# Edge-counting phase: one-hot operands merged into one two-slot ring, with merged semaphores, window index and range loads

A Trainium2 kernel in raw Bass, reviewed for correctness before it was run.

## The reference

~~~python
import numpy as np
import jax
import jax.numpy as jnp
def _softmax(x, axis=-1):
    return jax.nn.softmax(x, axis=axis)
def _gelu(x):
    return jax.nn.gelu(x, approximate=True)
def _silu(x):
    return jax.nn.silu(x)
def _sigmoid(x):
    return jax.nn.sigmoid(x)
def _layernorm(x, axis=-1, eps=1e-05):
    m = jnp.mean(x, axis=axis, keepdims=True)
    v = jnp.var(x, axis=axis, keepdims=True)
    return (x - m) / jnp.sqrt(v + eps)
def _scatter_add(tgt, idx, src, axis=0):
    return tgt.at[idx].add(src)
def _segment_sum(src, seg, n):
    return jax.ops.segment_sum(src, seg, n)
kernel_name = 'mk_gnn_resnorm_d2_gnn_r16_efde8f'
def setup_inputs(seed: int=0):
    np.random.seed(seed)
    _w = jnp.asarray
    def _rec_inputs():
        import jax
        import jax.numpy as jnp
        _gk = jax.random.key(seed)
        x = -6.415e-05 + 1 * jax.random.normal(jax.random.fold_in(_gk, 1), (625, 1024), jnp.float32)
        src = jax.random.randint(jax.random.fold_in(_gk, 2), (20000,), 0, 625, jnp.int32)
        dst = jax.random.randint(jax.random.fold_in(_gk, 3), (20000,), 0, 625, jnp.int32)
        _o = jnp.argsort(dst, stable=True)
        src = src[_o]
        dst = dst[_o]
        edge_type_8 = jax.random.randint(jax.random.fold_in(_gk, 13), (20000,), 0, 8, jnp.int32)
        return (x, src, dst, edge_type_8)
    x, src, dst, edge_type_8 = _rec_inputs()
    def _L0_gnn_setup():
        import jax, jax.numpy as jnp
        import numpy as np
        NEG_SLOPE = 0.1
        EPS = 1e-05
        key = jax.random.key(seed)
        k1, k2, k3, k4, k5 = jax.random.split(key, 5)
        N, E, DIN, DOUT = (625, 10000, 1024, 1024)
        x = jax.random.normal(k1, (N, DIN), dtype=jnp.float32)
        W = jax.random.normal(k2, (DIN, DOUT), dtype=jnp.float32) * 0.02
        a = jax.random.normal(k3, (1, 2 * DOUT), dtype=jnp.float32) * 0.02
        src = jax.random.randint(k4, (E,), 0, N, dtype=jnp.int64)
        dst = jax.random.randint(k5, (E,), 0, N, dtype=jnp.int64)
        return {'x': x, 'W': W, 'a': a, 'src': src, 'dst': dst}
    _L0_gnn_all = _L0_gnn_setup()
    _L0_gnn_in = {k: v for k, v in _L0_gnn_all.items() if k in ('W', 'a')}
    del _L0_gnn_all
    def _L1_gnn_setup():
        import jax, jax.numpy as jnp
        import numpy as np
        N, D, R, E = (625, 1024, 8, 5000)
        def _rgcn(x, edge_index, edge_type, weight, root, bias):
            src, dst = (edge_index[0], edge_index[1])
            msgs = x[src]
            out = x @ root + bias
            n = x.shape[0]
            for r in range(weight.shape[0]):
                mask = (edge_type == r).astype(x.dtype)
                sums = jax.ops.segment_sum(msgs * mask[:, None], dst, num_segments=n)
                cnt = jax.ops.segment_sum(mask, dst, num_segments=n)
                mean = sums / jnp.maximum(cnt, 1.0)[:, None]
                out = out + mean @ weight[r]
            return out
        key = jax.random.key(seed)
        ks = jax.random.split(key, 8)
        s = 1.0 / np.sqrt(D)
        x = jax.random.normal(ks[0], (N, D), dtype=jnp.float32)
        edge_index = jax.random.randint(ks[1], (2, E), 0, N, dtype=jnp.int64)
        edge_type = jax.random.randint(ks[2], (E,), 0, R, dtype=jnp.int64)
        weight = jax.random.normal(ks[3], (R, D, D), dtype=jnp.float32) * s
        root = jax.random.normal(ks[4], (D, D), dtype=jnp.float32) * s
        bias = jnp.zeros((D,), dtype=jnp.float32)
        w_gate = jax.random.normal(ks[5], (2 * D, D), dtype=jnp.float32) * (1.0 / np.sqrt(2 * D))
        b_gate = jnp.zeros((D,), dtype=jnp.float32)
        return {'x': x, 'edge_index': edge_index, 'edge_type': edge_type, 'weight': weight, 'root': root, 'bias': bias, 'w_gate': w_gate, 'b_gate': b_gate}
    _L1_gnn_all = _L1_gnn_setup()
    _L1_gnn_in = {k: v for k, v in _L1_gnn_all.items() if k in ('weight', 'root', 'bias', 'w_gate', 'b_gate')}
    del _L1_gnn_all
    return {'x': x, 'src': src, 'dst': dst, 'edge_type_8': edge_type_8, 'L0_gnn_W': _L0_gnn_in['W'], 'L0_gnn_a': _L0_gnn_in['a'], 'L1_gnn_weight': _L1_gnn_in['weight'], 'L1_gnn_root': _L1_gnn_in['root'], 'L1_gnn_bias': _L1_gnn_in['bias'], 'L1_gnn_w_gate': _L1_gnn_in['w_gate'], 'L1_gnn_b_gate': _L1_gnn_in['b_gate']}
def reference(x, src, dst, edge_type_8, L0_gnn_W, L0_gnn_a, L1_gnn_weight, L1_gnn_root, L1_gnn_bias, L1_gnn_w_gate, L1_gnn_b_gate):
    import jax
    import jax.numpy as jnp
    def _L0_gnn_ref(x, W, a, src, dst):
        import jax, jax.numpy as jnp
        import numpy as np
        NEG_SLOPE = 0.1
        EPS = 1e-05
        N = x.shape[0]
        d = W.shape[1]
        h = x @ W
        a_l, a_r = (a[0, :d], a[0, d:])
        al = h @ a_l
        ar = h @ a_r
        e = jnp.exp(-jax.nn.leaky_relu(al[src] + ar[dst], negative_slope=NEG_SLOPE))
        rowsum = jax.ops.segment_sum(e, src, num_segments=N)
        h_prime = jax.ops.segment_sum(e[:, None] * h[dst], src, num_segments=N)
        h_prime = h_prime / (rowsum[:, None] + EPS)
        return jax.nn.elu(h_prime)
    def _L1_gnn_ref(x, edge_index, edge_type, weight, root, bias, w_gate, b_gate):
        import jax, jax.numpy as jnp
        import numpy as np
        N, D, R, E = (625, 1024, 8, 5000)
        def _rgcn(x, edge_index, edge_type, weight, root, bias):
            src, dst = (edge_index[0], edge_index[1])
            msgs = x[src]
            out = x @ root + bias
            n = x.shape[0]
            for r in range(weight.shape[0]):
                mask = (edge_type == r).astype(x.dtype)
                sums = jax.ops.segment_sum(msgs * mask[:, None], dst, num_segments=n)
                cnt = jax.ops.segment_sum(mask, dst, num_segments=n)
                mean = sums / jnp.maximum(cnt, 1.0)[:, None]
                out = out + mean @ weight[r]
            return out
        u = _rgcn(x, edge_index, edge_type, weight, root, bias)
        z = jnp.concatenate([u, x], axis=1) @ w_gate + b_gate
        h = jnp.tanh(u) * z + x * (1.0 - z)
        return h
    edge_index = jnp.stack([src, dst])
    x = _layernorm(x + _L0_gnn_ref(x, L0_gnn_W, L0_gnn_a, src, dst), axis=-1)
    x = _layernorm(x + _L1_gnn_ref(x, edge_index, edge_type_8, L1_gnn_weight, L1_gnn_root, L1_gnn_bias, L1_gnn_w_gate, L1_gnn_b_gate), axis=-1)
    return x
_drawn_inputs = setup_inputs
def setup_inputs(seed=0):
    import zlib
    import numpy as np
    out = dict(_drawn_inputs(seed))
    spreads = {'L1_gnn_bias': (0.0, 0.1), 'L1_gnn_b_gate': (0.0, 0.1)}
    factors = {}
    for name, (base, spread) in spreads.items():
        noise = np.random.default_rng([zlib.crc32(name.encode()), seed]).standard_normal(out[name].shape)
        drawn = base * np.exp(spread * noise) if base else spread * noise
        out[name] = jnp.asarray(drawn.astype(out[name].dtype))
    for name, factor in factors.items():
        out[name] = (out[name] * factor).astype(out[name].dtype)
    return out
~~~

## The kernel before

This version passed the check below.

Parts that the change does not touch are left out, as marked.

~~~python
import concourse.bass as bass
from concourse import mybir
from contextlib import ExitStack
def gat_rgcn_kernel(nc, dst_cols, src_cols, type_cols, dst_units, xT, x, weights, a, bias, b_gate, counts_dram, out):
    f32 = mybir.dt.float32
    f32r = mybir.dt.float32r
    bf16 = mybir.dt.bfloat16
    f16 = mybir.dt.float16
    i32 = mybir.dt.int32
    i16 = mybir.dt.int16
    ALU = mybir.AluOpType
    ACT = mybir.ActivationFunctionType
    X = mybir.AxisListType.X
    ds = bass.ds
    N, D = x.shape
    P = 128
    KT = D // P
    NT = -(-N // P)
    NP = NT * P
    H2 = D // 2
    R = counts_dram.shape[0]
    EPS = 1e-5
    SLOPE = 0.1
    FLT_MAX = 3.4028234e38
    TILES = dst_cols.shape[1]
    DEPTH = 3
    PAIR = 2
    UNITS = dst_units.shape[0]
    WIN = P // R
    WINDOWS = NP // WIN
    HALF_W = WINDOWS // 2
    SUM_W = 5
    SPLIT = 320
    NE = N + N % 2
    NCOL = [(0, SPLIT), (SPLIT, NE - SPLIT)]
    RING = 4
    STEPS = R + 1
    ITEMS = 2 + 2 * KT
    GB = 3
    MEANS = 2 * KT
    def rows(t):
        return P if t < NT - 1 else N - P * (NT - 1)
    ctx = ExitStack()
    with ctx:
        def sem(name):
            return ctx.enter_context(nc.semaphore(name))
        def sb(name, shape, dt, where=ctx):
            return where.enter_context(nc.sbuf_tensor(name, shape, dt))
        M_hi = [sb("M_hi0", [P, KT, NP], f32r)]
        M_lo = [sb("M_lo0", [P, KT, NP], f32r)]
        w_raw = [sb(f"w_raw{b}", [P, H2], f32) for b in range(RING)]
        w_hi = [sb(f"w_hi{b}", [P, H2], f32r) for b in range(RING)]
        w_lo = [sb(f"w_lo{b}", [P, H2], f32r) for b in range(RING)]
        ident = sb("ident", [P, P], f32)
        ones = sb("ones", [P, P], f32)
        ones_r = sb("ones_r", [P, P], f32r)
        eps_col = sb("eps_col", [P, 1], f32)
        alr = sb("alr", [P, 2 * NT], f32)
        rowsum = sb("rowsum", [P, NT], f32)
        mv = sb("mv", [P, NT, 2], f32)
        rstd = sb("rstd", [P, NT], f32)
        stats = sb("stats", [P, 2, 2, 6], f32)
        with ExitStack() as counting:
            sb("under_M_lo1", [P, KT, NP], f32, counting)
            src_f = sb("src_f", [P, TILES], f32, counting)
            q_f = sb("q_f", [P, TILES], f32, counting)
            lohi_row = sb("lohi_row", [1, 2 * WINDOWS], i32, counting)
            win_base = sb("win_base", [P, WINDOWS], f32, counting)
            iota_node = sb("iota_node", [P, NP], f16, counting)
            zeros = sb("zeros", [P, P], bf16, counting)
            hot_src = sb("hot_src", [P, PAIR, DEPTH * NP], bf16, counting)
            hot_q = sb("hot_q", [P, PAIR, DEPTH * P], bf16, counting)
            with ExitStack() as setup:
                ints = sb("ints", [P, 3, TILES], i32, setup)
                iota_i = sb("iota_i", [P, NP], i32, setup)
                part_col = sb("part_col", [P, 1], f32, setup)
                win_edge = sb("win_edge", [P, 2], f32, setup)
                lohi = sb("lohi", [WINDOWS, 4], f32, setup)
            win_sb = [sb(f"win_sb{b}", [P, NP], f32, counting) for b in range(2)]
        M1 = sb("M1", [P, 2, KT, NP], f32r)
        M_lo.append(M1[:, 0, :, :])
        M_hi.append(M1[:, 1, :, :])
        h_parts = M1[:, :, :, :].rearrange("p s a b -> p s (a b)").rearrange("p s (l t n) -> p (s l) t n", l=2, t=NT)
        def h_part(low, half, t, p=P):
            return h_parts[0:p, ds(2 * half + low, 1), t, :].rearrange("p o n -> p (o n)")
        with ExitStack() as early:
            counts = sb("counts", [P, NT, R, NP], i16, early)
            counts_all = sb("counts_all", [P, NT, NP], f32, early)
            count_f = sb("count_f", [P, NT, SUM_W * WIN], f32, early)
            count_sum = sb("count_sum", [P, NT, SUM_W * WIN], f32, early)
            with ExitStack() as setup:
                type_f = sb("type_f", [P, TILES], f32, setup)
                units_i = sb("units_i", [UNITS, PAIR * P], i32, setup)
                unit_mm = sb("unit_mm", [UNITS, 2], f32, setup)
                unit_diag = sb("unit_diag", [UNITS, 2, UNITS + 1], f32, setup)
                iota_up = sb("iota_up", [P, UNITS], f32, setup)
                iota_down = sb("iota_down", [P, UNITS], f32, setup)
                reach = sb("reach", [WINDOWS, 2, UNITS], f32, setup)
            diag = sb("diag", [P, NT, P], f32, early)
            junk = sb("junk", [P, 2, H2], f32, early)
            dots = sb("dots", [P, 4 * NT], f32, early)
            a_bc = sb("a_bc", [P, 2 * D], f32, early)
            with ExitStack() as first:
                xT_raw = sb("xT_raw", [P, KT, N], f32, first)
            att = sb("att", [P, NT, NP], f32, early)
        with ExitStack() as late:
            x1_hi = sb("x1_hi", [P, NT, D], f32r, late)
# ... lines 108 to 114 left out
            with ExitStack() as agg:
                C_hi = sb("C_hi", [P, NT, NP], f32r, agg)
                inv = sb("inv", [P, NE], f32, agg)
                mt = [sb(f"mt{b}", [P, SPLIT], f32, agg) for b in range(4)]
                c16 = sb("c16", [P, NT, NP], i16, agg)
            with ExitStack() as final:
                xf = sb("xf", [P, NT, D], f32, final)
                zt = [sb(f"zt{b}", [P, H2], f32, final) for b in range(2)]
        ps = ctx.enter_context(nc.psum_tensor("ps", [P, 8 * H2], f32))
        def bank(b, p=P, c0=0, c=H2):
            return ps[0:p, b * H2 + c0:b * H2 + c0 + c]
        def pair(b, p=P):
            return ps[0:p, 2 * b * H2:2 * (b + 1) * H2]
        edges_here = sem("edges_here")
        xT_here = [sem(f"xT_here{k}") for k in range(KT)]
        a_here = sem("a_here")
        bias_here = sem("bias_here")
        x_here = sem("x_here")
        raw_here = [sem(f"raw_here{b}") for b in range(RING)]
        w_hi_done = sem("w_hi_done")
        w_lo_done = sem("w_lo_done")
        w_used = sem("w_used")
        pool_consts = sem("pool_consts")
        pool_step = sem("pool_step")
        dve_step = sem("dve_step")
        act_step = sem("act_step")
        consts_done = sem("consts_done")
        units_diag_done = sem("units_diag_done")
        units_bcast = sem("units_bcast")
        lohi_done = sem("lohi_done")
        lohi_turned = sem("lohi_turned")
        row_done = sem("row_done")
        built = [sem(f"built{s}") for s in range(PAIR)]
        slot_free = [sem(f"slot_free{s}") for s in range(PAIR)]
        window_counted = sem("window_counted")
        window_copied = sem("window_copied")
        turned = sem("turned")
        turned_read = sem("turned_read")
        flushed = sem("flushed")
        summed = sem("summed")
        xT_hi_done = sem("xT_hi_done")
        xT_lo_done = sem("xT_lo_done")
        u_ready = sem("u_ready")
        u_drained = sem("u_drained")
        h_hi_done = sem("h_hi_done")
        diag_done = sem("diag_done")
        ar_bcast = sem("ar_bcast")
        sum_done = sem("sum_done")
        leaky_done = sem("leaky_done")
        exp_done = sem("exp_done")
        att_done = sem("att_done")
        attT_ready = sem("attT_ready")
# ... lines 167 to 201 left out
        SEG_W = 0
        SEG_U = 2
        SEG_G = SEG_U + 2 * STEPS
        SEGS = SEG_G + 4
        BANKS_G = NT * (SEG_G)
        def chunk_rows(n, k):
            if n < SEG_G:
                return (n // 2) * D + k * P, (n % 2) * H2
            m = n - SEG_G
            return (STEPS + 1 + (1 - m % 2)) * D + k * P, (m // 2) * H2
        def closes(n):
            return not isinstance(n, int) or n < SEG_G or n % 2 == 1
        def used_before(n):
            if not isinstance(n, int) or n < SEG_G:
                return n * (KT - 1)
            return SEG_G * (KT - 1) + (n - SEG_G) * KT - (n - SEG_G) // 2
        def filled(n):
            if not isinstance(n, int) or n < SEG_G:
                return n * NT + NT
            return BANKS_G + NT * ((n - SEG_G) // 2 + 1)
        def items(v):
            return [divmod(i, NT) for i in range(v * KT * NT // HALF_W, (v + 1) * KT * NT // HALF_W)]
        def chunk_ends(v):
            return [k for k, t in items(v) if t == NT - 1]
        block = ctx.enter_context(nc.Block())
        @block.sync
        def _(sp):
            def load_chunk(n, k, at=None, first=False):
                if not first:
                    sp.wait_ge(w_lo_done, 8 * n + k - RING + 1)
                r0, c0 = at or chunk_rows(n, k)
                sp.dma_start(w_raw[k % RING][:, :], weights[ds(r0, P), c0:c0 + H2]).then_inc(raw_here[k % RING], 16)
            def load_ahead(n, last=False):
                for k in range(KT):
                    if k < KT - RING:
                        load_chunk(n, k + RING)
                    elif not last:
                        load_chunk(n + 1, k + RING - KT)
            sp.dma_start(ints[:, 0, :], dst_cols).then_inc(edges_here, 16)
            sp.dma_start(ints[:, 1, :], src_cols).then_inc(edges_here, 16)
            sp.dma_start(ints[:, 2, :], type_cols).then_inc(edges_here, 16)
            sp.dma_start(units_i[:, :], dst_units).then_inc(edges_here, 16)
            for k in range(KT):
# ... lines 245 to 249 left out
            load_ahead(1)
            sp.wait_ge(turned_read, 2 * WINDOWS + 1)
            for m in range(NT):
                sp.dma_start(counts_dram[:, m, :, :].rearrange("r p n -> p r n"), counts[:, m, :, :]).then_inc(flushed, 16)
# ... lines 254 to 260 left out
            def step_loads(i, last):
                for h in range(2):
                    n = 2 * i + SEG_U + h
                    for k in range(KT - RING):
                        load_chunk(n, k + RING, at=((i + 1) * D + (k + RING) * P, h * H2))
                    for k in range(RING):
                        load_chunk(n + 1, k, at=((i + 1 + h) * D + k * P, (1 - h) * H2))
                if not last:
                    sp.wait_ge(C_ready, i + 1)
                    sp.dma_start(c16[:, :, :], counts_dram[ds(i + 1, 1), :, :, :].rearrange("o m p n -> p (o m) n"))\
                      .then_inc(c16_here, 16)
            with sp.Fori(0, R // 2 - 1) as j:
# ... lines 273 to 279 left out
                sp.wait_ge(y2_done, t + 1)
                sp.dma_start(out[t * P:t * P + rows(t), :], u[0:rows(t), t, :]).then_inc(out_done, 16)
            sp.wait_ge(out_done, 16 * NT)
        @block.gpsimd
        def _(pool):
            steps = [0]
            def step(ins):
                steps[0] += 1
                ins.then_inc(pool_step, 1)
                pool.wait_ge(pool_step, steps[0])
            pool.sem_inc(m_lo_done, 4)
            pool.iota(iota_i[:, :], pattern=[[1, NP]], base=0, channel_multiplier=0).then_inc(pool_consts, 1)
            pool.iota(part_col[:, :], pattern=[[0, 1]], base=0, channel_multiplier=1,
                      allow_small_or_imprecise_dtypes=True).then_inc(pool_consts, 1)
            pool.iota(iota_up[:, :], pattern=[[1, UNITS]], base=1, channel_multiplier=0,
                      allow_small_or_imprecise_dtypes=True).then_inc(pool_consts, 1)
            pool.iota(iota_down[:, :], pattern=[[-1, UNITS]], base=1000, channel_multiplier=0,
                      allow_small_or_imprecise_dtypes=True).then_inc(pool_consts, 1)
            pool.iota(win_base[:, :], pattern=[[P, WINDOWS]], base=0, channel_multiplier=0,
                      allow_small_or_imprecise_dtypes=True).then_inc(pool_consts, 1)
            def split_chunk(n, k):
                pool.wait_ge(w_hi_done, 8 * n + k + 1)
                pool.tensor_tensor(w_lo[k % RING][:, :], w_raw[k % RING][:, :], w_hi[k % RING][:, :].bitcast(f32),
                                   ALU.subtract).then_inc(w_lo_done, 1)
            def split_ahead(n, last=False):
                for k in range(KT):
                    if k < KT - RING:
                        split_chunk(n, k + RING)
                    elif not last:
                        split_chunk(n + 1, k + RING - KT)
            def add_relations(half, v):
                pool.wait_ge(turned_read, 2 * (HALF_W * half + v + 1) + 1)
                cols = ds((HALF_W * half + v + 1 - SUM_W) * WIN, SUM_W * WIN)
                n = [(v + 1) // SUM_W * 2 * R - 2 * R]
                def ordered(ins):
                    n[0] += 1
                    ins.then_inc(summed, 1)
                    pool.wait_ge(summed, (HALF_W // SUM_W * 2 * R) * half + n[0])
                ordered(pool.tensor_copy(count_sum[:, :, :], counts[:, :, 0, cols]))
                for r in range(1, R):
                    ordered(pool.tensor_copy(count_f[:, :, :], counts[:, :, r, cols]))
                    ordered(pool.tensor_tensor(count_sum[:, :, :], count_sum[:, :, :], count_f[:, :, :], ALU.add))
                ordered(pool.tensor_copy(counts_all[:, :, cols], count_sum[:, :, :]))
            for k in range(KT):
                if k < RING:
                    split_chunk(0, k)
                pool.wait_ge(xT_hi_done, k + 1)
                pool.tensor_tensor(M_lo[0][:, k, 0:N], xT_raw[:, k, :], M_hi[0][:, k, 0:N].bitcast(f32),
                                   ALU.subtract).then_inc(xT_lo_done, 1)
            with pool.Fori(0, 2) as half:
                for v in range(HALF_W):
                    for k in chunk_ends(v):
                        split_chunk(half + (k + RING) // KT, (k + RING) % KT)
                    if v % SUM_W == SUM_W - 1:
                        add_relations(half, v)
            for t in range(NT):
                pool.wait_ge(x1_hi_done, t + 1)
                pool.tensor_tensor(x1_lo[0:rows(t), t, :], u[0:rows(t), t, :], x1_hi[0:rows(t), t, :].bitcast(f32),
                                   ALU.subtract).then_inc(x1_lo_done, 1)
            def means(i, odd, half):
                for e in range(half * MEANS // 2, (half + 1) * MEANS // 2):
                    c0, cn = NCOL[e % 2]
                    pool.wait_ge(m_hi_done, MEANS * i + e + 1)
                    pool.tensor_tensor(M_lo[1 - odd][:, e // 2, c0:c0 + cn], mt[e % 4][:, 0:cn],
                                       M_hi[1 - odd][:, e // 2, c0:c0 + cn].bitcast(f32), ALU.subtract)\
                        .then_inc(m_lo_done, 1)
            def step_work(i, odd):
                for half in range(2):
                    split_ahead(2 * i + SEG_U + half)
                    means(i, odd, half)
            with pool.Fori(0, R // 2) as j:
                for s in range(2):
                    step_work(2 * j + s, s)
# ... lines 353 to 355 left out
            for t in range(NT):
                r = slice(0, rows(t))
                if t == 0:
                    pool.wait_ge(g_drained, 3 + ITEMS * R)
                pool.tensor_tensor(xf[r, t, :], x1_hi[r, t, :].bitcast(f32), x1_lo[r, t, :].bitcast(f32), ALU.add)\
                    .then_inc(xf_done, 1)
            split_ahead(SEG_G + 1)
            for t in range(NT):
                r = slice(0, rows(t))
                pool.wait_ge(tanh_done, t + 1)
                pool.wait_ge(xf_done, t + 1)
                pool.tensor_tensor(u[r, t, :], u[r, t, :], xf[r, t, :], ALU.subtract).then_inc(d_done, 1)
            split_ahead(SEG_G + 2)
            split_ahead(SEG_G + 3, last=True)
        @block.scalar
        def _(act):
# ... lines 372 to 399 left out
            with act.Fori(0, 2) as half:
# ... lines 401 to 413 left out
                for t in range(NT):
                    act.wait_ge(u_ready, NT * half + t + 1)
                    nc.scalar.copy(h_part(0, half, t, rows(t)), bank(t, rows(t))).then_inc(h_hi_done, 1)
            act.wait_ge(ar_bcast, 1)
            act.wait_ge(diag_done, 1)
# ... lines 419 to 459 left out
            for t in range(NT):
                for kh in range(2):
                    it = 2 * t + kh
                    act.wait_ge(uT_ready, it + 1)
                    nc.scalar.copy(M_hi[0][:, 4 * kh:4 * kh + 4, t * P:t * P + rows(t)],
                                   bank(5 + it % GB).rearrange("p (k n) -> p k n", k=4)[:, :, 0:rows(t)])\
                      .then_inc(uT_hi_done, 1)
            split_ahead(SEG_G + 1)
# ... lines 468 to 476 left out
        def _(dve):
# ... lines 478 to 482 left out
            v = nc.vector
            dve.sem_inc(u_drained, NT)
            dve.sem_inc(g_drained, 3)
            v.memset(ones[:, :], 1.0)
            v.memset(zeros[:, :], 0.0)
# ... lines 488 to 492 left out
            dve.wait_ge(pool_consts, 5)
            step(v.tensor_copy(iota_node[:, :], iota_i[:, :]))
            step(v.tensor_scalar(ident[:, :], iota_node[:, 0:P], part_col[:, :], None, ALU.is_equal))
            v.tensor_scalar(win_edge[:, 0:1], part_col[:, :], float(WIN), None, ALU.mult)
            step(v.tensor_scalar(win_edge[:, 1:2], part_col[:, :], float(WIN), float(WIN - 1), ALU.mult, ALU.add))
            dve.wait_ge(edges_here, 64)
            v.tensor_reduce(unit_mm[:, 0:1], units_i[:, :], X, ALU.max)
            step(v.tensor_reduce(unit_mm[:, 1:2], units_i[:, :], X, ALU.min))
            for c in range(2):
                d = v.tensor_scalar(unit_diag[:, c, 0:UNITS], ident[0:UNITS, 0:UNITS], unit_mm[:, c:c + 1], None, ALU.mult)
            d.then_inc(units_diag_done, 1)
            v.tensor_copy(src_f[:, :], ints[:, 1, :])
            step(v.tensor_copy(q_f[:, :], ints[:, 0, :]))
            step(v.tensor_copy(type_f[:, :], ints[:, 2, :]))
            step(v.scalar_tensor_tensor(q_f[:, :], q_f[:, :], float(R), type_f[:, :], ALU.mult, ALU.add))
            dve.wait_ge(units_bcast, 1)
            step(v.scalar_tensor_tensor(reach[:, 0, :], ps[0:WINDOWS, 4 * H2:4 * H2 + UNITS], win_edge[0:WINDOWS, 0:1],
                                        iota_down[0:WINDOWS, :], ALU.is_ge, ALU.mult))
            step(v.scalar_tensor_tensor(reach[:, 1, :], ps[0:WINDOWS, 5 * H2:5 * H2 + UNITS], win_edge[0:WINDOWS, 1:2],
                                        iota_up[0:WINDOWS, :], ALU.is_le, ALU.mult))
            step(v.tensor_reduce(lohi[:, 0:2], reach[:, :, :], X, ALU.max))
            step(v.tensor_scalar(lohi[:, 2:3], lohi[:, 0:1], -1.0, 1000.0, ALU.mult, ALU.add))
            v.tensor_scalar(lohi[:, 3:4], lohi[:, 2:3], 1.0, lohi[:, 1:2], ALU.add, ALU.max).then_inc(lohi_done, 1)
            dve.wait_ge(lohi_turned, 1)
            v.tensor_copy(lohi_row[:, 0:WINDOWS], ps[0:1, 6 * H2:6 * H2 + WINDOWS])
            v.tensor_copy(lohi_row[:, WINDOWS:2 * WINDOWS], ps[0:1, 7 * H2:7 * H2 + WINDOWS]).then_inc(row_done, 1)
            dve.wait_ge(row_done, 1)
            turn = dve.alloc_register("dve_turn")
            dve.reg_mov(turn, 0)
            with dve.Fori(0, 2) as half:
                for v_ in range(HALF_W):
                    w = HALF_W * half + v_
                    lo = dve.value_load(lohi_row[0:1, ds(w, 1)], min_val=0, max_val=UNITS - 1)
                    hi = dve.value_load(lohi_row[0:1, ds(w + WINDOWS, 1)], min_val=1, max_val=UNITS)
                    with dve.Fori(lo, hi) as unit:
                        dve.reg_add(turn, turn, 1)
                        n = dve.snap(turn, min_val=1, max_val=WINDOWS * UNITS)
                        for s in range(PAIR):
                            col = ds(unit * PAIR + s, 1)
                            dve.wait_ge(slot_free[s], n)
                            v.tensor_scalar(hot_src[:, s, ds((n % DEPTH) * NP, NP)], iota_node[:, :], src_f[:, col], None, ALU.is_equal)
                            v.tensor_scalar(hot_q[:, s, ds((n % DEPTH) * P, P)], iota_node[:, 0:P], win_base[:, ds(w, 1)], q_f[:, col],
                                            ALU.add, ALU.is_equal).then_inc(built[s], 1)
                for t in range(NT):
                    r = slice(0, rows(t))
                    dve.wait_ge(h_hi_done, NT * half + t + 1)
                    if t == 0:
                        dve.wait_ge(a_here, 16)
                    for lr in range(2):
                        v.scalar_tensor_tensor(junk[r, lr, :], bank(t, rows(t)), 1.0, a_bc[r, ds(half * H2 + lr * D, H2)],
                                               ALU.mult, ALU.mult, accum_out=dots[r, ds(half * 2 * NT + lr * NT + t, 1)])
                    v.tensor_tensor(h_part(1, half, t, rows(t)), bank(t, rows(t)), h_part(0, half, t, rows(t)).bitcast(f32),
                                    ALU.subtract).then_inc(u_drained, 1)
                    dve.wait_ge(u_drained, NT * half + t + 1 + NT)
            step(v.tensor_tensor(alr[:, :], dots[:, 0:2 * NT], dots[:, 2 * NT:4 * NT], ALU.add))
            for t in range(NT):
                d = v.tensor_scalar(diag[:, t, :], ident[:, :], alr[:, NT + t:NT + t + 1], None, ALU.mult)
            d.then_inc(diag_done, 1)
            for t in range(NT):
                r = slice(0, rows(t))
                dve.wait_ge(sum_done, t + 1)
                v.scalar_tensor_tensor(att[r, t, :], att[r, t, :], SLOPE, att[r, t, :], ALU.mult, ALU.max)\
                    .then_inc(leaky_done, 1)
            dve.wait_ge(summed, 2 * HALF_W // SUM_W * 2 * R)
            for t in range(NT):
                r = slice(0, rows(t))
# ... lines 559 to 561 left out
            dve.wait_ge(att_done, NT)
            step(v.tensor_scalar(rowsum[:, :], rowsum[:, :], EPS, None, ALU.add))
            step(v.reciprocal(rowsum[:, :], rowsum[:, :]))
            for t in range(NT):
# ... lines 566 to 577 left out
            def elu_end(t):
                r = slice(0, rows(t))
                dve.wait_ge(elu_exp, t + 1)
                dve.wait_ge(hp_read, t + 1)
                step(v.scalar_tensor_tensor(gt[t % 2][r, :], et[t % 2][r, :], -1.0, gt[t % 2][r, :], ALU.add, ALU.add))
                step(v.tensor_tensor(u[r, t, :], gt[t % 2][r, :], u[r, t, :], ALU.add))
                for c in range(2):
                    s_ = v.bn_stats(stats[r, t % 2, c, :], u[r, t, c * H2:(c + 1) * H2])
# ... lines 586 to 612 left out
            def add_u(i, half, t):
                r = slice(0, rows(t))
                dve.wait_ge(u_ready, 2 * NT * i + NT * (SEG_U + half) + t + 1)
                v.tensor_tensor(u[r, t, half * H2:(half + 1) * H2], bank(t, rows(t)), u[r, t, half * H2:(half + 1) * H2],
                                ALU.add).then_inc(u_drained, 1)
            def invert(i, q):
                c0, cn = NCOL[q]
                dve.wait_ge(g_ready, ITEMS * i + q + 1)
                v.tensor_scalar(inv[:, c0:c0 + cn], bank(5 + q, c=cn), 1.0, None, ALU.max).then_inc(g_drained, 1)
                dve.wait_ge(g_drained, ITEMS * i + 3 + q + 1)
                v.reciprocal(inv[:, c0:c0 + cn], inv[:, c0:c0 + cn]).then_inc(inv_ready, 1)
            def scale_mean(i, e):
# ... lines 625 to 629 left out
                dve.wait_ge(m_lo_done, MEANS * i + e + 1)
                v.tensor_tensor(mt[e % 4][:, 0:cn], bank(5 + q % GB, c=cn), inv[:, c0:c0 + cn], ALU.mult)\
                    .then_inc(g_drained, 1)
            def step_work(i):
# ... lines 634 to 646 left out
            for half in range(2):
                for t in range(NT):
                    add_u(R, half, t)
                for t, kh in [(t, kh) for t in range(NT) for kh in range(2)][half * NT:(half + 1) * NT]:
                    it = 2 * (2 * t + kh) + 1
                    dve.wait_ge(xt2_ready, it + 1)
                    v.tensor_copy(M_lo[1][:, 4 * kh:4 * kh + 4, t * P:t * P + rows(t)],
                                  bank(5 + it % GB).rearrange("p (k n) -> p k n", k=4)[:, :, 0:rows(t)])\
                        .then_inc(xt2_lo_done, 1)
            for t in range(NT):
                for kh in range(2):
                    it = 2 * t + kh
                    dve.wait_ge(uT_hi_done, it + 1)
                    v.tensor_tensor(M_lo[0][:, 4 * kh:4 * kh + 4, t * P:t * P + rows(t)],
                                    bank(5 + it % GB).rearrange("p (k n) -> p k n", k=4)[:, :, 0:rows(t)],
                                    M_hi[0][:, 4 * kh:4 * kh + 4, t * P:t * P + rows(t)].bitcast(f32), ALU.subtract)\
                        .then_inc(uT_lo_done, 1)
            for half in range(2):
                for t in range(NT):
                    r, c = slice(0, rows(t)), slice(half * H2, (half + 1) * H2)
                    z = zt[t % 2]
                    dve.wait_ge(u_ready, BANKS_G + NT * half + t + 1)
                    v.tensor_tensor(z[r, :], bank(t, rows(t)), bg_bc[r, c], ALU.add).then_inc(u_drained, 1)
                    dve.wait_ge(u_drained, BANKS_G + NT * half + t + 1 + NT)
                    dve.wait_ge(d_done, t + 1)
                    step(v.tensor_tensor(z[r, :], z[r, :], u[r, t, c], ALU.mult))
                    step(v.scalar_tensor_tensor(u[r, t, c], xf[r, t, c], 2.0, z[r, :], ALU.mult, ALU.add))
                    if half:
                        for hh in range(2):
                            s_ = v.bn_stats(stats[r, t % 2, hh, :], u[r, t, hh * H2:(hh + 1) * H2])
                        step(s_)
                        v.bn_aggr(mv[r, t, :], stats[r, t % 2, :, :]).then_inc(var_done, 1)
            for t in range(NT):
                r = slice(0, rows(t))
                dve.wait_ge(std2_done, t + 1)
                step(v.reciprocal(rstd[r, t:t + 1], rstd[r, t:t + 1]))
                v.tensor_scalar(u[r, t, :], u[r, t, :], mv[r, t, 0:1], rstd[r, t:t + 1], ALU.subtract, ALU.mult)\
                    .then_inc(y2_done, 1)
        @block.tensor
        def _(pe):
            mm = nc.tensor.matmul
            for s in range(PAIR):
                pe.sem_inc(slot_free[s], DEPTH)
            pe.wait_ge(units_diag_done, 1)
            for c in range(2):
                last = mm(ps[0:WINDOWS, (4 + c) * H2:(4 + c) * H2 + UNITS], ones[0:UNITS, 0:WINDOWS],
                          unit_diag[:, c, 0:UNITS], start=True, stop=True)
            last.then_inc(units_bcast, 1)
            pe.wait_ge(lohi_done, 1)
            for c in range(2):
                last = mm(ps[0:1, (6 + c) * H2:(6 + c) * H2 + WINDOWS], lohi[:, 2 + c:3 + c],
                          ident[0:WINDOWS, 0:WINDOWS], start=True, stop=True)
            last.then_inc(lohi_turned, 1)
            pe.wait_ge(row_done, 1)
            turn = pe.alloc_register("pe_turn")
            pe.reg_mov(turn, 0)
            def product_item(k, t, lhs_hi, lhs_lo, opens, closes_):
                c = slice(t * P, t * P + rows(t))
                o = bank(t, rows(t))
                mm(o, lhs_hi[:, k, c], w_hi[k % RING][:, :], start=opens, stop=False)
                mm(o, lhs_lo[:, k, c], w_hi[k % RING][:, :], start=False, stop=False)
                last = mm(o, lhs_hi[:, k, c], w_lo[k % RING][:, :], start=False, stop=closes_)
                if closes_:
                    last.then_inc(u_ready, 1)
                elif t == NT - 1:
                    last.then_inc(w_used, 1)
            def turn_back(w, v, part):
                pe.wait_ge(turned_read, 2 * w + part + 1)
                if part == 0:
                    pe.wait_ge(window_copied, w + 2)
                for j, m in enumerate(range(NT - 1) if part == 0 else [NT - 1]):
                    last = nc.tensor.transpose(bank(7, c0=j * P, c=P), win_sb[v % 2][:, m * P:(m + 1) * P], ident[:, :])
                last.then_inc(turned, 1)
            with pe.Fori(0, 2) as half:
                for v in range(HALF_W):
                    w = HALF_W * half + v
                    lo = pe.value_load(lohi_row[0:1, ds(w, 1)], min_val=0, max_val=UNITS - 1)
                    hi = pe.value_load(lohi_row[0:1, ds(w + WINDOWS, 1)], min_val=1, max_val=UNITS)
                    pe.wait_ge(window_copied, w + 1)
                    for c in range(2):
                        mm(bank(5 + c, c=2), zeros[:, :], zeros[:, 0:2], start=True, stop=False, skip_group_check=True)
                    with pe.Fori(lo, hi) as unit:
                        pe.reg_add(turn, turn, 1)
                        n = pe.snap(turn, min_val=1, max_val=WINDOWS * UNITS)
                        for s in range(PAIR):
                            pe.wait_ge(built[s], n)
                            for c in range(2):
                                last = mm(bank(5 + c, c=SPLIT), hot_q[:, s, ds((n % DEPTH) * P, P)],
                                          hot_src[:, s, ds((n % DEPTH) * NP + c * SPLIT, SPLIT)],
                                          start=False, stop=False, skip_group_check=True)
                            last.then_inc(slot_free[s], 1)
                    for c in range(2):
                        last = mm(bank(5 + c, c=2), zeros[:, :], zeros[:, 0:2], start=False, stop=True,
                                  skip_group_check=True)
                    last.then_inc(window_counted, 1)
                    if v:
                        turn_back(w - 1, v - 1, 1)
                    for k, t in items(v):
                        if t == 0:
                            pe.wait_ge(w_lo_done, 8 * half + k + 1)
                            pe.wait_ge(xT_lo_done, k + 1)
                        if k == 0:
                            pe.wait_ge(u_drained, NT * half + t + 1)
                        product_item(k, t, M_hi[0], M_lo[0], k == 0, k == KT - 1)
                    turn_back(w, v, 0)
                    if v == HALF_W - 1:
                        turn_back(w, v, 1)
            def product(n, lhs_hi, lhs_lo, before, open_=True, close=True):
                for k in range(KT):
                    pe.wait_ge(w_lo_done, 8 * n + k + 1)
                    for t in range(NT):
                        if k == 0 and open_ and before is not None:
                            pe.wait_ge(u_drained, before + t + 1)
                        product_item(k, t, lhs_hi, lhs_lo, open_ and k == 0, close and k == KT - 1)
            pe.wait_ge(turned_read, 2 * WINDOWS + 1)
            pe.wait_ge(diag_done, 1)
            for c in range(2):
                last = mm(bank(5 + c, c=SPLIT), ones[:, :], diag[:, :, :].rearrange("p a b -> p (a b)")[:, c * SPLIT:(c + 1) * SPLIT],
                          start=True, stop=True)
            last.then_inc(ar_bcast, 1)
# ... lines 767 to 775 left out
            for t in range(NT):
# ... lines 777 to 779 left out
                for half in range(2):
                    o = bank(2 * (t % 3) + half, rows(t))
                    for d in range(NT):
                        k = slice(0, rows(d))
                        mm(o, M_hi[0][k, d, c], h_parts[k, 2 * half, d, :], start=d == 0, stop=False)
                        mm(o, M_lo[0][k, d, c], h_parts[k, 2 * half, d, :], start=False, stop=False)
                        last = mm(o, M_hi[0][k, d, c], h_parts[k, 2 * half + 1, d, :], start=False, stop=d == NT - 1)
                last.then_inc(hp_ready, 1)
            for t in range(NT):
# ... lines 789 to 796 left out
            def aggregate(i, half):
                if half == 0:
                    pe.wait_ge(C_ready, i + 1)
                for q in range(0 if half == 0 else 2 + MEANS // 2, 2 + (half + 1) * MEANS // 2):
                    c0, cn = NCOL[q % 2]
                    o = bank(5 + q % GB, c=cn)
                    pe.wait_ge(g_drained, ITEMS * i + q + 1)
                    for m in range(NT):
# ... lines 805 to 853 left out
def kernel(**inputs):
# ... lines 855 to 884 left out
    args = [nc.dram_tensor(name, v.shape, mybir.dt.from_np(v.dtype), kind="ExternalInput").ap() for name, v in arrays.items()]
    counts = nc.dram_tensor("counts_dram", (relations, -(-n // 128), 128, 128 * -(-n // 128)), mybir.dt.int16, kind="Internal").ap()
    out = nc.dram_tensor("out", (n, d), mybir.dt.float32, kind="ExternalOutput").ap()
# ... lines 888 to 890 left out
~~~

## The change

The change cuts overhead in the phase that counts edges per destination, relation and source. The one-hot operands of both tiles of a unit move into one buffer `hot` with two slots instead of three, and a single `built` / `slot_free` pair replaces a semaphore per tile. The window's base becomes an immediate added to a float row `iota_q`, which is moved on by half the windows after each half, so the table `win_base` goes away. The slot offset and tile index are snapped into registers once per unit, and the window ranges are loaded through one shared helper.

~~~diff
--- before.py
+++ after.py
@@ -22,10 +22,11 @@
     EPS = 1e-5
     SLOPE = 0.1
     FLT_MAX = 3.4028234e38
     TILES = dst_cols.shape[1]
-    DEPTH = 3
+    DEPTH = 2
     PAIR = 2
+    HOT = PAIR * (NP + P)
     UNITS = dst_units.shape[0]
     WIN = P // R
     WINDOWS = NP // WIN
     HALF_W = WINDOWS // 2
@@ -64,13 +65,12 @@
             sb("under_M_lo1", [P, KT, NP], f32, counting)
             src_f = sb("src_f", [P, TILES], f32, counting)
             q_f = sb("q_f", [P, TILES], f32, counting)
             lohi_row = sb("lohi_row", [1, 2 * WINDOWS], i32, counting)
-            win_base = sb("win_base", [P, WINDOWS], f32, counting)
+            iota_q = sb("iota_q", [P, P], f32, counting)
             iota_node = sb("iota_node", [P, NP], f16, counting)
             zeros = sb("zeros", [P, P], bf16, counting)
-            hot_src = sb("hot_src", [P, PAIR, DEPTH * NP], bf16, counting)
-            hot_q = sb("hot_q", [P, PAIR, DEPTH * P], bf16, counting)
+            hot = sb("hot", [P, DEPTH * HOT], bf16, counting)
             with ExitStack() as setup:
                 ints = sb("ints", [P, 3, TILES], i32, setup)
                 iota_i = sb("iota_i", [P, NP], i32, setup)
                 part_col = sb("part_col", [P, 1], f32, setup)
@@ -143,10 +143,10 @@
         units_bcast = sem("units_bcast")
         lohi_done = sem("lohi_done")
         lohi_turned = sem("lohi_turned")
         row_done = sem("row_done")
-        built = [sem(f"built{s}") for s in range(PAIR)]
-        slot_free = [sem(f"slot_free{s}") for s in range(PAIR)]
+        built = sem("built")
+        slot_free = sem("slot_free")
         window_counted = sem("window_counted")
         window_copied = sem("window_copied")
         turned = sem("turned")
         turned_read = sem("turned_read")
@@ -222,8 +222,13 @@
         def items(v):
             return [divmod(i, NT) for i in range(v * KT * NT // HALF_W, (v + 1) * KT * NT // HALF_W)]
         def chunk_ends(v):
             return [k for k, t in items(v) if t == NT - 1]
+        PE_ENGINE, DVE_ENGINE = mybir.EngineType.PE, mybir.EngineType.DVE
+        def window_range(engine, w):
+            why = "a count of units of the edge list, worked out above"
+            return [nc.values_load(lohi_row[0:1, ds(w + c * WINDOWS, 1)], engines=(engine,), min_val=c, max_val=UNITS - 1 + c,
+                                   skip_runtime_bounds_check_because=why) for c in range(2)]
         block = ctx.enter_context(nc.Block())
         @block.sync
         def _(sp):
             def load_chunk(n, k, at=None, first=False):
@@ -294,9 +299,9 @@
             pool.iota(iota_up[:, :], pattern=[[1, UNITS]], base=1, channel_multiplier=0,
                       allow_small_or_imprecise_dtypes=True).then_inc(pool_consts, 1)
             pool.iota(iota_down[:, :], pattern=[[-1, UNITS]], base=1000, channel_multiplier=0,
                       allow_small_or_imprecise_dtypes=True).then_inc(pool_consts, 1)
-            pool.iota(win_base[:, :], pattern=[[P, WINDOWS]], base=0, channel_multiplier=0,
+            pool.iota(iota_q[:, :], pattern=[[1, P]], base=0, channel_multiplier=0,
                       allow_small_or_imprecise_dtypes=True).then_inc(pool_consts, 1)
             def split_chunk(n, k):
                 pool.wait_ge(w_hi_done, 8 * n + k + 1)
                 pool.tensor_tensor(w_lo[k % RING][:, :], w_raw[k % RING][:, :], w_hi[k % RING][:, :].bitcast(f32),
@@ -521,19 +526,21 @@
             dve.reg_mov(turn, 0)
             with dve.Fori(0, 2) as half:
                 for v_ in range(HALF_W):
                     w = HALF_W * half + v_
-                    lo = dve.value_load(lohi_row[0:1, ds(w, 1)], min_val=0, max_val=UNITS - 1)
-                    hi = dve.value_load(lohi_row[0:1, ds(w + WINDOWS, 1)], min_val=1, max_val=UNITS)
+                    lo, hi = window_range(DVE_ENGINE, w)
                     with dve.Fori(lo, hi) as unit:
                         dve.reg_add(turn, turn, 1)
                         n = dve.snap(turn, min_val=1, max_val=WINDOWS * UNITS)
+                        at = dve.snap((n % DEPTH) * HOT)
+                        tile = dve.snap(unit * PAIR)
+                        dve.wait_ge(slot_free, n)
                         for s in range(PAIR):
-                            col = ds(unit * PAIR + s, 1)
-                            dve.wait_ge(slot_free[s], n)
-                            v.tensor_scalar(hot_src[:, s, ds((n % DEPTH) * NP, NP)], iota_node[:, :], src_f[:, col], None, ALU.is_equal)
-                            v.tensor_scalar(hot_q[:, s, ds((n % DEPTH) * P, P)], iota_node[:, 0:P], win_base[:, ds(w, 1)], q_f[:, col],
-                                            ALU.add, ALU.is_equal).then_inc(built[s], 1)
+                            v.tensor_scalar(hot[:, ds(at + s * NP, NP)], iota_node[:, :], src_f[:, ds(tile + s, 1)], None,
+                                            ALU.is_equal)
+                            v.tensor_scalar(hot[:, ds(at + PAIR * NP + s * P, P)], iota_q[:, :], float(P * v_),
+                                            q_f[:, ds(tile + s, 1)], ALU.add, ALU.is_equal).then_inc(built, 1)
+                v.tensor_scalar(iota_q[:, :], iota_q[:, :], float(P * HALF_W), None, ALU.add)
                 for t in range(NT):
                     r = slice(0, rows(t))
                     dve.wait_ge(h_hi_done, NT * half + t + 1)
                     if t == 0:
@@ -684,10 +691,9 @@
                     .then_inc(y2_done, 1)
         @block.tensor
         def _(pe):
             mm = nc.tensor.matmul
-            for s in range(PAIR):
-                pe.sem_inc(slot_free[s], DEPTH)
+            pe.sem_inc(slot_free, DEPTH)
             pe.wait_ge(units_diag_done, 1)
             for c in range(2):
                 last = mm(ps[0:WINDOWS, (4 + c) * H2:(4 + c) * H2 + UNITS], ones[0:UNITS, 0:WINDOWS],
                           unit_diag[:, c, 0:UNITS], start=True, stop=True)
@@ -719,23 +725,23 @@
                 last.then_inc(turned, 1)
             with pe.Fori(0, 2) as half:
                 for v in range(HALF_W):
                     w = HALF_W * half + v
-                    lo = pe.value_load(lohi_row[0:1, ds(w, 1)], min_val=0, max_val=UNITS - 1)
-                    hi = pe.value_load(lohi_row[0:1, ds(w + WINDOWS, 1)], min_val=1, max_val=UNITS)
+                    lo, hi = window_range(PE_ENGINE, w)
                     pe.wait_ge(window_copied, w + 1)
                     for c in range(2):
                         mm(bank(5 + c, c=2), zeros[:, :], zeros[:, 0:2], start=True, stop=False, skip_group_check=True)
                     with pe.Fori(lo, hi) as unit:
                         pe.reg_add(turn, turn, 1)
                         n = pe.snap(turn, min_val=1, max_val=WINDOWS * UNITS)
+                        at = pe.snap((n % DEPTH) * HOT)
                         for s in range(PAIR):
-                            pe.wait_ge(built[s], n)
+                            pe.wait_ge(built, n * PAIR + (s + 1 - PAIR))
                             for c in range(2):
-                                last = mm(bank(5 + c, c=SPLIT), hot_q[:, s, ds((n % DEPTH) * P, P)],
-                                          hot_src[:, s, ds((n % DEPTH) * NP + c * SPLIT, SPLIT)],
+                                last = mm(bank(5 + c, c=SPLIT), hot[:, ds(at + PAIR * NP + s * P, P)],
+                                          hot[:, ds(at + s * NP + c * SPLIT, SPLIT)],
                                           start=False, stop=False, skip_group_check=True)
-                            last.then_inc(slot_free[s], 1)
+                        last.then_inc(slot_free, 1)
                     for c in range(2):
                         last = mm(bank(5 + c, c=2), zeros[:, :], zeros[:, 0:2], start=False, stop=True,
                                   skip_group_check=True)
                     last.then_inc(window_counted, 1)
~~~

## The check

The check is the build for the chip, then a run in the instruction-level simulator with its race detector on. The run must end, and the outputs must be finite and agree with the reference within bounds. The ways it can end:

A. it passes
B. a data race: two accesses to the same memory (SBUF, PSUM or DRAM) that nothing orders, a PSUM bank conflict among them
C. a semaphore race: a wait that different increments can meet, or an increment or clear that is not ordered with a wait and can change what the wait sees
D. deadlock or hang: instructions wait on each other for ever, whether the build finds the cycle, the simulator stops, or the run times out
E. NaN or inf turns up in an output or on the way
F. wrong values: finite, but they differ from the reference by more than the check allows
G. a read of memory that was never written or still holds another tile's data, or an access out of bounds
H. the build refuses the kernel: no space, an operand or instruction that the hardware rules do not allow, or a check of the builder such as low-precision accumulation
I. the chip stops the program with an error

## The review, before the run

Sizes used: NP = 640, WIN = 16, WINDOWS = 40, HALF_W = 20 and HOT = 2·(640+128) = 1536. TILES should be about 158 (20000 edges in pairs of 128), so UNITS is about 79.

**Ring counts (safe).** `pe.sem_inc(slot_free, DEPTH)` starts `slot_free` at 2, and unit n waits for n. Unit 3 reuses slot 1 and needs the value 3, which is the increment on the last matmul of unit 1. `built` gains two per unit. PE waits for `n * PAIR + (s + 1 - PAIR)`, which is 2n−1 and then 2n. Only DVE raises `built` and only PE raises `slot_free`, so no wait can be met by a stranger's increment.

**Layout of `hot` (safe).** Sources sit at `at + s*NP`, and window hots at `at + 1280 + s*128`. The last one ends at `at + 1536`, and two slots make 3072 elements.

**Window index (values safe).** `iota_q` holds 0..127, plus 2560 in the second half, and the immediate is `float(P * v_)`. The sum is 128·w + column, as before. All values stay below 2^24, so float32 is exact.

**`iota_q` between the halves (safe).** The update carries no `step`. The five waits `dve.wait_ge(u_drained, NT * half + t + 1 + NT)` follow it and wait on later DVE instructions. The kernel already relies on in-order DVE completion this way.

**Memory under M1.** `M1` takes over the `counting` region. `under_M_lo1` covers the first 20480 bytes, which is `M1[:, 0]`. The other counting buffers lie under `M1[:, 1]`. `h_part(low, half, t)` selects block 2·half + low, so the second half's `h` is written straight over those buffers.

The new offsets inside `M1[:, 1]` are roughly:
- `src_f` at 0
- `q_f` at 632
- `lohi_row` at 1264
- `iota_q` at 1584–2096
- `iota_node` at 2096
- `zeros` at 3376
- `hot` at 3632–9776
- `win_sb` at 9776–14896

The total fits in 20480 bytes.

`win_sb0` now reaches into the high block of the second half (0–10240). PE's `turned_read` wait for 2·WINDOWS+1 precedes `ar_bcast`, and ACT waits for `ar_bcast` right after its loop. ACT's reads of the turned windows therefore all come before its `h` copies, and `win_sb` is closed.

**Least trusted: `iota_q` in the second half.** The statement `v.tensor_scalar(iota_q[:, :], iota_q[:, :], float(P * HALF_W), None, ALU.add)` also runs when half = 1. There its result is never used, but it still reads and writes roughly bytes 1584–2096.

ACT's `nc.scalar.copy(h_part(0, half, t, rows(t)), bank(t, rows(t)))` writes bytes 0–2048 for t = 0 and 2048–4096 for t = 1. Both overlap `iota_q`, on the same partitions.

ACT is ordered behind PE's last count, and through `built` behind the last hot build. The update comes after that last `built` increment and carries no increment of its own. DVE's next act is `dve.wait_ge(h_hi_done, ...)`, which waits for the ACT copy itself. DVE's next increment, on `u_drained`, comes after that wait.

PE's `u_drained` waits in the second half ask for at most 10, which the first half already supplied. No chain therefore leads from the update to the ACT copy.

The Trainium skill's "Trainium Architecture — The Big Picture" says engines run in parallel and synchronize only through semaphores. In likely timing the update finishes long before the copy, so values would be right, but the two writes are unordered. The old `win_base` was only read, always under a later `built`, so the previous version had no such access.

In the first half the `h` copies go to `M1[:, 0]`, and there is no overlap.

**Other points.** `pool_consts` still counts five iotas against `dve.wait_ge(pool_consts, 5)`. The range helper loads the same cells with the same limits. The snapped `at` and `tile` rest on the builder inferring their ranges, a small build risk.

Chances: A 0.10, B 0.81, C 0.02, D 0.02, E 0.005, F 0.015, G 0.01, H 0.015, I 0.005.

Forecast: B

## The result

The version failed with a data race.

~~~text
RaceCondition: Single-core race (core 0)
WRITE(M1) without proper synchronization with prior op WRITE(iota_q) which is DVE instruction #515, but this WRITE is only synchronized with DVE instructions through #514.
Prior Instruction I-4444 : DVE TensorScalarPtr out=[dt.float32@iota_q_set:[[128, 128], [1, 128]]] in=[dt.float32@iota_q_set:[[128, 128], [1, 128]], 2560] op0=AluOpType.add reverse0=False op1=AluOpType.bypass reverse1=False apply_transpose=False is_tensor_scalar_addr=False is_scalar_tensor_tensor=False is_tensor_tensor_scan=False negate_second_output=False 
Current Instruction I-2233 : ACT TensorCopy out=[dt.float32r@M1_set:R[Activation_tmp_2240][[10240, 128], [1, 512]]] in=[dt.float32@ps_set:[[4096, 128], [1, 512]]]  update:S[h_hi_done]++1
~~~

## The repair

A later version passed the same check. Against the failing version:

~~~diff
--- before.py
+++ after.py
@@ -60,19 +60,18 @@
         rowsum = sb("rowsum", [P, NT], f32)
         mv = sb("mv", [P, NT, 2], f32)
         rstd = sb("rstd", [P, NT], f32)
         stats = sb("stats", [P, 2, 2, 6], f32)
         with ExitStack() as counting:
             sb("under_M_lo1", [P, KT, NP], f32, counting)
             src_f = sb("src_f", [P, TILES], f32, counting)
             q_f = sb("q_f", [P, TILES], f32, counting)
             lohi_row = sb("lohi_row", [1, 2 * WINDOWS], i32, counting)
-            iota_q = sb("iota_q", [P, P], f32, counting)
             iota_node = sb("iota_node", [P, NP], f16, counting)
             zeros = sb("zeros", [P, P], bf16, counting)
             hot = sb("hot", [P, DEPTH * HOT], bf16, counting)
             with ExitStack() as setup:
                 ints = sb("ints", [P, 3, TILES], i32, setup)
                 iota_i = sb("iota_i", [P, NP], i32, setup)
                 part_col = sb("part_col", [P, 1], f32, setup)
                 win_edge = sb("win_edge", [P, 2], f32, setup)
                 lohi = sb("lohi", [WINDOWS, 4], f32, setup)
@@ -83,18 +82,19 @@
         h_parts = M1[:, :, :, :].rearrange("p s a b -> p s (a b)").rearrange("p s (l t n) -> p (s l) t n", l=2, t=NT)
         def h_part(low, half, t, p=P):
             return h_parts[0:p, ds(2 * half + low, 1), t, :].rearrange("p o n -> p (o n)")
         with ExitStack() as early:
             counts = sb("counts", [P, NT, R, NP], i16, early)
             counts_all = sb("counts_all", [P, NT, NP], f32, early)
             count_f = sb("count_f", [P, NT, SUM_W * WIN], f32, early)
             count_sum = sb("count_sum", [P, NT, SUM_W * WIN], f32, early)
             with ExitStack() as setup:
+                iota_q = sb("iota_q", [P, P], f32, setup)
                 type_f = sb("type_f", [P, TILES], f32, setup)
                 units_i = sb("units_i", [UNITS, PAIR * P], i32, setup)
                 unit_mm = sb("unit_mm", [UNITS, 2], f32, setup)
                 unit_diag = sb("unit_diag", [UNITS, 2, UNITS + 1], f32, setup)
                 iota_up = sb("iota_up", [P, UNITS], f32, setup)
                 iota_down = sb("iota_down", [P, UNITS], f32, setup)
                 reach = sb("reach", [WINDOWS, 2, UNITS], f32, setup)
             diag = sb("diag", [P, NT, P], f32, early)
             junk = sb("junk", [P, 2, H2], f32, early)
@@ -481,18 +481,19 @@
         @block.vector
         def _(dve):
             steps = [0]
             def step(ins):
                 steps[0] += 1
                 ins.then_inc(dve_step, 1)
                 dve.wait_ge(dve_step, steps[0])
             v = nc.vector
             dve.sem_inc(u_drained, NT)
+            dve.sem_inc(built, PAIR - 1)
             dve.sem_inc(g_drained, 3)
             v.memset(ones[:, :], 1.0)
             v.memset(zeros[:, :], 0.0)
             v.memset(ones_r[:, :].bitcast(f32), 1.0)
             v.memset(eps_col[:, :], EPS)
             v.memset(rowsum[:, :], 1.0)
             v.memset(mv[:, :, :], 1.0)
             step(v.memset(dots[:, :], 0.0))
             dve.wait_ge(pool_consts, 5)
@@ -729,19 +730,19 @@
                     lo, hi = window_range(PE_ENGINE, w)
                     pe.wait_ge(window_copied, w + 1)
                     for c in range(2):
                         mm(bank(5 + c, c=2), zeros[:, :], zeros[:, 0:2], start=True, stop=False, skip_group_check=True)
                     with pe.Fori(lo, hi) as unit:
                         pe.reg_add(turn, turn, 1)
                         n = pe.snap(turn, min_val=1, max_val=WINDOWS * UNITS)
                         at = pe.snap((n % DEPTH) * HOT)
                         for s in range(PAIR):
-                            pe.wait_ge(built, n * PAIR + (s + 1 - PAIR))
+                            pe.wait_ge(built, n * PAIR + s)
                             for c in range(2):
                                 last = mm(bank(5 + c, c=SPLIT), hot[:, ds(at + PAIR * NP + s * P, P)],
                                           hot[:, ds(at + s * NP + c * SPLIT, SPLIT)],
                                           start=False, stop=False, skip_group_check=True)
                         last.then_inc(slot_free, 1)
                     for c in range(2):
                         last = mm(bank(5 + c, c=2), zeros[:, :], zeros[:, 0:2], start=False, stop=True,
                                   skip_group_check=True)
                     last.then_inc(window_counted, 1)
~~~

## Which parts matter

Each of these was run through the same check:

- only the part of the repair at lines 92 to 92 (from `type_f = sb("type_f", [P, TILES], f32, setup)`) of the failing version: was refused by the build ("ValueError: Tensor name 'iota_q' already used (TensorDebugInfo(tensor_name='iota_q', format='NC', shape=VecI64([128, 128]))) /   line 895, in kernel: gat_rgcn_kernel(nc, *args, counts, out) /   line 92, in gat_rgcn_kernel: iota_q = sb("iota_q", [P, P], f32, setup)")
- only the part of the repair at lines 490 to 490 (from `dve.sem_inc(g_drained, 3)`) of the failing version: failed with a data race ("RaceCondition: Single-core race (core 0) / READ(hot) without proper synchronization with prior op WRITE(hot) which is DVE instruction #27, but this READ is only synchronized with DVE instructions through #26. / Prior Instruction I-2980 : DVE TensorScalarPtr out=[dt.bfloat16@hot_set:R[DVE_tmp_2978][[3072, 128], [1, 640]]] in=[dt.float16@iota_node_set:[[640, 128], [1, 640]], dt.float32@src_f_set:R[DVE_tmp_2985][[158, 128], [1, 1]]] op0=AluOpType.is_equal reverse0=False op1=AluOpType.bypass reverse1=False apply_transpose=False is_tensor_scalar_addr=False is")
- only the part of the repair at lines 738 to 738 (from `pe.wait_ge(built, n * PAIR + (s + 1 - PAIR))`) of the failing version: deadlocked ("DeadlockException: Deadlock detected! / simulate(): machine quiescent with 7 timeline(s) still parked — deadlock: /   core 0 I-10226: parked on SemWait { wait: SyncWait { sync_type: semaphore, id: 129, ant_name: Some("built"), wait_mode: sem_ge_reg, wait_value: None, wait_reg: Some("PE_tmp_7349") }, receive_overhead_ns: 12 }")
- the repair without its part at lines 69 to 69 (from `iota_q = sb("iota_q", [P, P], f32, counting)`) of the failing version: was refused by the build ("ValueError: Tensor name 'iota_q' already used (TensorDebugInfo(tensor_name='iota_q', format='NC', shape=VecI64([128, 128]))) /   line 896, in kernel: gat_rgcn_kernel(nc, *args, counts, out) /   line 92, in gat_rgcn_kernel: iota_q = sb("iota_q", [P, P], f32, setup)")
- the repair without its part at lines 490 to 490 (from `dve.sem_inc(g_drained, 3)`) of the failing version: deadlocked ("DeadlockException: Deadlock detected! / simulate(): machine quiescent with 7 timeline(s) still parked — deadlock: /   core 0 I-10226: parked on SemWait { wait: SyncWait { sync_type: semaphore, id: 129, ant_name: Some("built"), wait_mode: sem_ge_reg, wait_value: None, wait_reg: Some("PE_tmp_7349") }, receive_overhead_ns: 12 }")
- the repair without its part at lines 738 to 738 (from `pe.wait_ge(built, n * PAIR + (s + 1 - PAIR))`) of the failing version: failed with a data race ("RaceCondition: Single-core race (core 0) / READ(hot) without proper synchronization with prior op WRITE(hot) which is DVE instruction #27, but this READ is only synchronized with DVE instructions through #26. / Prior Instruction I-2980 : DVE TensorScalarPtr out=[dt.bfloat16@hot_set:R[DVE_tmp_2978][[3072, 128], [1, 640]]] in=[dt.float16@iota_node_set:[[640, 128], [1, 640]], dt.float32@src_f_set:R[DVE_tmp_2985][[158, 128], [1, 1]]] op0=AluOpType.is_equal reverse0=False op1=AluOpType.bypass reverse1=False apply_transpose=False is_tensor_scalar_addr=False is")

## Why

**Cause.** `M1` is allocated after the `counting` stack closes, so it takes that stack's bytes. `under_M_lo1` fills `M1[:, 0]`, and the other counting buffers lie under `M1[:, 1]`. `h_part` picks block `2 * half + low`, so the `h` copies with half = 1 land on them. `src_f`, `q_f` and `lohi_row` come first (632 + 632 + 320 bytes). Packed in order, `iota_q` then takes roughly bytes 1584–2096 of `M1[:, 1]`, across the high parts of t = 0 and t = 1.

The change added a write to that buffer: `v.tensor_scalar(iota_q[:, :], iota_q[:, :], float(P * HALF_W), None, ALU.add)`. It stands after the unit loops, carries no increment, and also runs in the second half, where its result is never used.

**Order of events.** The last hot build raises `built`. PE waits for it, and ACT comes behind PE. The update follows that build on DVE. DVE's next wait, `h_hi_done`, is for ACT's copy, and its `u_drained` increments come later still. In the second half PE asks `u_drained` for at most 10. The initial 5 and the first half's 5 already give that, so nothing leads from the update to ACT's copy.

**The numbers match.** Leave out semaphore and register work. DVE then issues 26 instructions up to `lohi_row`, and each unit adds four. The first half adds the update and 15 instructions for `h`. The second update is therefore number 26 + 4U + 16 + 1, where U counts the unit visits of both halves. The tool prints 158 columns for `src_f`, which makes 79 units. If each of the 39 borders between 40 windows falls inside a unit, U is 118, and the update is #515. The last build is then #514, where the message's synchronized range ends.

**Repair.** Two lines act together: `iota_q` is dropped from `counting` and becomes the first tensor of the second `setup` stack. There it lies under `diag`, which in the code shown only DVE writes, after its loop. `junk`, which DVE already writes in the first half, starts 2560 bytes in, beyond `iota_q`. ACT's copy no longer touches these bytes, so this is a cure and does not merely quiet the checker. The unused second update still runs.

**The `built` lines are a separate, neutral pair.** `dve.sem_inc(built, PAIR - 1)` preloads 1, and the wait becomes `n * PAIR + s`. The builds required stay 2n−1 and 2n. Each line needs the other:

- With the preload alone, PE's first wait, for 1, is met before any build. The tool names DVE #27, which by the same count is the first hot build.
- With the wait alone, a unit's second wait needs 2n+1, which is the next unit's first build. At the end of the first half's windows, DVE goes on to wait for `h_hi_done`. PE stands at the last unit's wait, before the products that close t = 3 and t = 4 of that half, and DVE waits for the copies of all five t. The tool shows the parked wait on `built`; this placing of it is from the code.

**Not settled.** The move by itself, without the `built` pair, was not run: each run that split the move was refused over the doubled name `iota_q`. The runs that kept the move but broke the `built` pair failed before the second half's copies by this reading, so they say nothing about the move. That the move alone suffices rests on the layout and on the unchanged thresholds.

## On a chip

The hazard is real by the Trainium skill's "Trainium Architecture — The Big Picture", which says engines synchronize only through semaphores and that unsynced access to the same memory is a hazard. If the update's write landed after ACT's copy, it would replace part of `h`. By the code, the update sits directly behind the last build, while PE and ACT still have work to do before the copy, so harm looks unlikely; nothing shown measures it.

## The review in hindsight

The forecast, the two writes and the missing edge were all right. The deciding step was to notice that the update "also runs when half = 1" and to lay `iota_q` over `h_part` with byte offsets. The review then asked which DVE increment after the update any other engine waits for, and counted `u_drained` to 10. The tool's #514 and #515 are that gap.

One closed suspicion was argued loosely. For `win_sb` the review says ACT "waits for `ar_bcast` right after its loop" and concludes that its reads "therefore all come before its `h` copies". The `h` copies are inside that loop, ahead of the wait, so a wait after them cannot show what precedes them. The repaired version passed, with `win_sb` still reaching into that block, so no harm came of it.

## What to carry to other kernels

When a read-only table becomes a buffer that is updated in place, find what shares its bytes later. A last read may have been covered by an increment that the new last write comes after. Trace the update in the final trip of the loop too, where its result is unused but its write still happens. When a semaphore's starting value and its wait thresholds change together, check them as a pair: here either half alone gave a race or a deadlock.
